# Graph attention layer, then top-2 mixture-of-experts feed-forward, with residuals and normalisation

A Trainium2 kernel in raw Bass, and a series of changes to it. Each change is traced through the code, then its result is given.

The kernel pipelines 16 batches through `slots`: in slot s each engine works on several batches at once, with `at(k)` naming batch s + k, and slots 4 to 13 run inside a `Fori` loop. The tensor engine forms projections, scores and masked sums in PSUM, the scalar engine evaluates relu, exponentials and copies, the vector engine builds masks, values and top-2 routing, and the pool engine adds halves and residuals and scatters rows to DRAM by expert. Each softmax weight is factored into exponentials of its two scores, one pair for positive logits and one for the rest, selected by `G` and `adjn`. After the slots, 71 blocks of 256 rows pass through the expert layers, and a final loop combines the two expert outputs per token. Semaphores order the engines against each other: on most of them each batch adds a fixed number of increments, and waits name batch number times that number plus an offset.

## The inputs

The reference program's inputs, by name, type and shape:

~~~text
x: float32 [16, 512, 128]
adj: int32 [16, 512, 512]
L0_gnn_W: float32 [128, 128]
L0_gnn_a: float32 [4, 64]
L0_ffn_Wg: float32 [8, 128]
L0_ffn_bg: float32 [8]
L0_ffn_W1: float32 [8, 512, 128]
L0_ffn_b1: float32 [8, 512]
L0_ffn_W2: float32 [8, 128, 512]
L0_ffn_b2: float32 [8, 128]
~~~

## The kernel

This version passes the check below. Parts that the changes do not touch are left out, as marked.

~~~python
from contextlib import ExitStack
import concourse.bass as bass
from concourse import mybir
ALU = mybir.AluOpType
ACT = mybir.ActivationFunctionType
AX = mybir.AxisListType
F32 = mybir.dt.float32
BF16 = mybir.dt.bfloat16
FP16 = mybir.dt.float16
I32 = mybir.dt.int32
P = 128
NB = 16
N = 512
D = 128
NT = N // P
H = 4
HD = D // H
E = 8
HID = 512
NC = HID // P
TOK = NB * N
TILES = TOK // P
EPS = 1e-5
SLOPE = 0.2
SHIFT = 60.0
VW = 2 * (HD + 1)
BLK = 256
BT = BLK // P
CAP = TOK + BLK
BLOCKS = 2 * TOK // BLK + E - 1
TAB = BLOCKS + 1
XS_ROWS = E * CAP + BLK
ROW = D + 2
XSCALE = 1024.0
C_ID, C_TRI, C_SEL, C_MASK, C_REV, C_BASE, C_TOK, C_IOTA, C_HALF, C_ONE = range(10)
_W = [P, P, H * P, H, E, E, TILES, TAB, NT, P]
_O = [sum(_W[:k]) for k in range(len(_W))]
NCONST = sum(_W)
# ... lines 39 to 41 left out
    def put(k, v):
        c[:, _O[k]:_O[k] + _W[k]] = v
# ... lines 44 to 57 left out
    def __init__(self, base, i=None, unroll=2):
        self.p, self.q = base % 2, base % 4
        if i is None:
            self.n, self.h, self.f = base, base // 2, base // 4
        else:
            self.n, self.h = i * unroll + base, i * (unroll // 2) + base // 2
            self.f = i + base // 4
def ge(eng, sem, value):
    if isinstance(value, int) and value <= 0:
        return
    eng.wait_ge(sem, value)
def hold(eng, sem, value, turns):
    if isinstance(value, int) and value <= 0:
        return
    eng.wait_ge(sem, value)
    eng.sem_inc(turns, 1)
class Chain:
    def __init__(self, eng, sem, per, n):
        self.eng, self.sem, self.per, self.n, self.k = eng, sem, per, n, 0
    def did(self, ins):
        self.k += 1
        ins.then_inc(self.sem, 1)
    def now(self):
        return self.n * self.per + self.k
    def wait(self):
        self.eng.wait_ge(self.sem, self.now())
    def after(self, k):
        self.eng.wait_ge(self.sem, self.n * self.per + k)
FAR = 1e30
ACT_HEADS = H - 1
FILLS = ACT_HEADS * NT
LN_STEPS, S_STEPS, MX_STEPS, ARG_STEPS, X_STEPS, ATT_STEPS, RT_STEPS = 8, 4, 2, 6, 4, 4, 24
RT_SEL, RT_DM = 13, 14
def build(nc, x, adj, W, a, Wg, bg, W1, b1, W2, b2, const, out):
    with ExitStack() as ctx:
        def sb(name, shape, dt=F32):
            return ctx.enter_context(nc.sbuf_tensor(name, shape, dt))
        def ps(name, shape, dt=F32):
            return ctx.enter_context(nc.psum_tensor(name, shape, dt))
        def sem(name):
            return ctx.enter_context(nc.semaphore(name))
        xs = nc.dram_tensor("expert_rows", [XS_ROWS, ROW], F32, kind="Internal").ap()
        ybuf = nc.dram_tensor("expert_out", [2 * TOK, D], F32, kind="Internal").ap()
        cst = sb("cst", [P, NCONST])
        def C(k, rows=P):
            return cst[0:rows, _O[k]:_O[k] + _W[k]]
# ... lines 104 to 115 left out
        G = sb("G", [P, 2, H, NT, N], BF16)
# ... lines 117 to 131 left out
        V = sb("V", [P, 2, 2, NT, H, VW])
        V3 = sb("V3", [P, 2, NT, H, VW], BF16)
        T = sb("T", [P, NT, H, 2, HD + 1])
# ... lines 135 to 147 left out
        OH = sb("OH", [P, 2, NT, E])
# ... lines 149 to 153 left out
        PR = sb("PR", [P, 2, TILES])
# ... lines 155 to 161 left out
        WT = sb("WT", [P, D])
# ... lines 163 to 197 left out
        TR = bank[4]
        HP = bank[5]
        MS = bank[7]
        AD = bank[4][:, :].bitcast(BF16).rearrange("p (a n) -> p a n", a=2)
# ... lines 202 to 226 left out
        S = {n: sem(n) for n in names.split()}
# ... lines 228 to 237 left out
        XSPLIT = 3 * NT
        SMALL = 8
        def slots(eng, body, last, first=-1):
            for s in range(first, 4):
                body(lambda k, s=s: Batch(s + k) if 0 <= s + k < NB else None)
            with eng.Fori(0, 5) as i:
                for u in range(2):
                    body(lambda k, u=u: Batch(4 + u + k, i))
            for s in range(14, last + 1):
                body(lambda k, s=s: Batch(s + k) if 0 <= s + k < NB else None)
        def blocks(eng, body):
            for k in range(4):
                body(Batch(k))
            with eng.Fori(0, BLOCKS // 4 - 1) as i:
                for k in range(4):
                    body(Batch(4 + k, i, 4))
            for k in range(BLOCKS // 4 * 4, BLOCKS):
                body(Batch(k))
        def steps(eng, body):
            def fixed(s):
                return lambda k: Batch(s + k) if 0 <= s + k < BLOCKS else None
# ... lines 259 to 267 left out
        def _(sp):
            sp.dma_start(cst[:, :], const).then_inc(S["ld_const"], 16)
            sp.dma_start(Wr[:, :], W).then_inc(S["ld_small"], 16)
            for k in range(2):
                for h in range(H):
                    lo = HD * (1 - k)
                    sp.dma_start(acol[HD * h:HD * (h + 1), k:k + 1],
                                 a[h:h + 1, lo:lo + HD].rearrange("h d -> d h")).then_inc(S["ld_small"], 16)
            sp.dma_start(Wgr[:, :], Wg).then_inc(S["ld_small"], 16)
            sp.dma_start(b1r[:, :], b1.rearrange("e (c p) -> (e c) p", p=P)).then_inc(S["ld_small"], 16)
# ... lines 278 to 280 left out
            def load_adj(B):
                ge(sp, S["adj_cast"], B.n - 1)
                sp.dma_start(adji[:, B.p], adjd[bass.ds(B.n, 1)].rearrange("b p t m -> p (b t) m")) \
                  .then_inc(ld_adj[B.p], 16)
# ... lines 285 to 297 left out
            sp.wait_ge(S["pads_ready"], 16 * (E + 1))
            sp.wait_ge(scattered[0], 16 * 2 * NT * NB // 2)
            sp.wait_ge(scattered[1], 16 * 2 * NT * NB // 2)
            def load_rows(B):
                ge(sp, S["bt_ready"], B.n - 3)
                ge(sp, S["bidx_steps"], B.n * 2 - 6)
                r = sp.value_load(tab[0:1, 0, bass.ds(B.n, 1)], min_val=0, max_val=E * CAP)
                sp.dma_start(xb[:, B.q], xs[bass.ds(r, BLK), :].rearrange("(t p) w -> p t w", p=P)) \
                  .then_inc(ld_rows[B.q], 16)
# ... lines 307 to 309 left out
            def load_y(n, q, k):
                ge(sp, stored[k], q * 16)
                for c in range(2):
                    sp.dma_start(yin[:, k, c], yd[:, c, bass.ds(n * NT, NT), :]).then_inc(ld_y[k], 16)
# ... lines 314 to 321 left out
        def _(pool):
            def rstd(name, mv, rs, B, ready):
                hold(pool, ready, B.n * LN_STEPS + LN_STEPS, S["pool_turns"])
                c = Chain(pool, S[name], 2, B.n)
                c.did(pool.tensor_scalar(rs[:, :], mv[:, :, 1], 1.0, EPS, ALU.mult, ALU.add))
                hold(pool, S[name], c.now(), S["pool_turns"])
                c.did(pool.tensor_tensor(rs[:, :], rs[:, :], C(C_HALF), ALU.pow))
            def scatter(Z, js):
                if js[0] == 0:
                    hold(pool, S["rt_steps"], Z.n * RT_STEPS + RT_STEPS, S["pool_turns"])
                    hold(pool, S["hi_ready"], Z.n + 1, S["pool_turns"])
                    hold(pool, S["lo_ready"], Z.n + 1, S["pool_turns"])
                for j in js:
                    for k in range(2):
                        pool.indirect_dma_start(
                            xs, bass.IndirectOffsetOnAxis(ap=idx[:, Z.p, k, j:j + 1], axis=0),
                            rowt[:, Z.p, j, :], None).then_inc(scattered[Z.p], 16)
            def residual(R, half):
                ts = slice(2 * half, 2 * half + 2)
                hold(pool, S["t_steps"], R.n * NT + 2 * half + 2, S["pool_turns"])
                pool.tensor_tensor(T[:, ts, :, 0, :], T[:, ts, :, 0, :], T[:, ts, :, 1, :], ALU.add) \
                    .then_inc(S["sum_ready"], 1)
            def add(R, half):
                hold(pool, S["att_steps"], R.n * ATT_STEPS + 2 * half + 2, S["pool_turns"])
                xh = xr[:, bass.ds(R.n * NT + 2 * half, 2), :]
                pool.tensor_tensor(xh, xh, att[:, 2 * half:2 * half + 2, :], ALU.add).then_inc(S["x1_ready"], 1)
            def body(at):
                L, M, R, Q, Z = at(2), at(0), at(-1), at(-2), at(-3)
                if Q:
                    add(Q, 1)
                if Z:
                    scatter(Z, [0])
                if Q:
                    hold(pool, S["xn2_ready"], Q.n * NT, S["pool_turns"])
                    hold(pool, S["nb2_ready"], Q.n, S["pool_turns"])
                    rstd("rstd2", mv2, rs2, Q, S["ln2"])
                if M:
                    hold(pool, S["v_steps"], M.n * X_STEPS + X_STEPS, S["pool_turns"])
                    hold(pool, S["o_ready"], (M.n - 1) * NT, S["pool_turns"])
                    pool.tensor_tensor(V[:, M.p, 1].rearrange("p t h v -> p (t h v)"),
                                       V[:, M.p, 0].rearrange("p t h v -> p (t h v)"),
                                       Vhi[:, M.p, 0].rearrange("p t h v -> p (t h v)"), ALU.subtract) \
                        .then_inc(S["rest_ready"], 1)
                if Z:
                    scatter(Z, [1])
                if R:
                    residual(R, 0)
                if Z:
                    scatter(Z, [2])
                if R:
                    add(R, 0)
                if L:
                    hold(pool, S["xn_ready"], L.n * NT, S["pool_turns"])
                    hold(pool, S["nb1_ready"], L.n, S["pool_turns"])
                    rstd("rstd1", mv1, rs1, L, S["ln1"])
                if Z:
                    scatter(Z, [3])
                if R:
                    residual(R, 1)
            hold(pool, S["ld_const"], 16, S["pool_turns"])
            pool.dma_start(b2b[:, :, :].rearrange("p e d -> p (e d)"),
                           b2.rearrange("e d -> (e d)").partition_broadcast(P)).then_inc(S["small_ready"], 16)
            pool.dma_start(bgb[:, :], bg.partition_broadcast(P)).then_inc(S["small_ready"], 16)
            slots(pool, body, 18, -2)
            def send(B):
# ... lines 387 to 395 left out
        def _(act):
            act.wait_ge(S["scale_ready"], 1)
            for u in range(2 * E):
                act.wait_ge(S["w_pe"], u + 1)
                dst = W1h[:, 0, u, :] if u < E else W2h[:, 0, u - E, :, :].rearrange("p c d -> p (c d)")
                act.activation(dst, bank[u % 4][:, :], ACT.Copy,
                               scale=sc[:, 3:4] if u < E else sc[:, 7:8]).then_inc(S["w_act"], 1)
            def relu(M, ks):
                for k in ks:
                    h, mt = k // NT, k % NT
                    act.wait_ge(S["z_ready"], M.n * FILLS + k + 1)
                    if k == 0:
                        act.wait_ge(S["s_steps"], M.n * S_STEPS + S_STEPS)
                        ge(act, S["o_ready"], (M.n - 1) * NT)
                    act.activation(G[:, M.p, h, mt, :], zb[k % 2][:, :], ACT.Relu,
                                   bias=s2c[:, M.p, mt, h:h + 1]).then_inc(S["z_used"], 1)
            def normalise(dst, src, rs, nb, ready):
                for j in range(NT):
                    act.activation(dst[:, j, :], src[:, j, :], ACT.Identity, bias=nb[:, j:j + 1],
                                   scale=rs[:, j:j + 1]).then_inc(ready, 1)
            def body(at):
                F, M, Q = at(1), at(0), at(-2)
                if F:
                    act.wait_ge(S["nb1_ready"], F.n + 1)
                    ge(act, S["xT_ready"], F.n)
                    normalise(xn, xr[:, bass.ds(F.n * NT, NT), :], rs1, nb1, S["xn_ready"])
                if M:
                    relu(M, [0, 1])
                    act.wait_ge(S["arg_steps"], M.n * ARG_STEPS + ARG_STEPS)
                    ge(act, S["t_steps"], (M.n - 1) * NT)
                    act.activation(Ex[:, M.p], arg[:, :, :, :], ACT.Exp).then_inc(S["exp_ready"], 1)
                if F:
                    act.wait_ge(S["xT_ready"], F.n + 1)
                    ge(act, S["h_ready"], F.n)
                    act.activation(xnT[:, :], TR[:, :], ACT.Copy).then_inc(S["xnT_ready"], 1)
                if M:
                    relu(M, [2, 3])
                if Q:
                    act.wait_ge(S["nb2_ready"], Q.n + 1)
# ... lines 435 to 445 left out
                if F:
# ... lines 447 to 449 left out
                    ge(act, S["mx_steps"], (F.n - 1) * MX_STEPS)
                    act.activation(rows[:, F.p, :], rowp, ACT.Copy).then_inc(S["rows_ready"], 1)
                if M:
                    relu(M, [6])
# ... lines 454 to 458 left out
                for g in range(2):
                    if M:
                        relu(M, [7 + g])
                    if F:
                        act.wait_ge(S["awayT_ready"], F.n * 2 + g + 1)
                        if g == 0:
                            ge(act, S["z_ready"], (F.n - 1) * FILLS)
                            ge(act, S["gh_ready"], (F.n - 1) * NT)
                            ge(act, S["adjn_ready"], F.n - 1)
                        act.activation(thr[:, F.p, 2 * g:2 * g + 2, :], AD[:, :, 0:N], ACT.Copy) \
                           .then_inc(S["thr_ready"], 1)
                if M:
                    relu(M, [9, 10])
                if Q:
                    act.wait_ge(S["rt_steps"], Q.n * RT_STEPS + RT_DM)
                    act.activation(ed[:, :], dm[:, :], ACT.Exp).then_inc(S["ed_ready"], 1)
                if M:
                    relu(M, [11])
            slots(act, body, 17)
            def hidden(at):
                X, U = at(2), at(1)
                if X:
                    act.wait_ge(S["bt_ready"], X.n + 1)
                    ge(act, S["up_ready"], (X.n - 1) * NC)
                    act.activation(xt[:, X.p], XTp[X.p], ACT.Copy).then_inc(S["xt_ready"], 1)
                if U:
                    ge(act, S["split_steps"], (U.n - 1) * 2)
                    ex = act.value_load(tab[0:1, 1, bass.ds(U.n, 1)], min_val=0, max_val=E - 1)
                    for c in range(NC):
                        if c % 2 == 0:
                            act.wait_ge(S["up_ready"], U.n * NC + c + 2)
                        act.activation(h32[:, U.p, c, :], Up[U.p][c // 2][:, (c % 2) * BLK:(c % 2 + 1) * BLK],
                                       ACT.Relu, bias=b1s[:, bass.ds(ex * NC + c, 1)], scale=sc[:, 10:11]) \
                           .then_inc(S["hid_ready"], 1)
            act.wait_ge(S["tab_ready"], 1)
            steps(act, hidden)
            def store(n, q, k):
                act.wait_ge(S["final_ready"], n * NT + NT)
                act.dma_start(outd[:, bass.ds(n * NT, NT), :], yin[:, k, 1]).then_inc(stored[k], 16)
# ... lines 498 to 503 left out
        def _(dve):
# ... lines 505 to 557 left out
            for u in range(2 * E):
# ... lines 559 to 561 left out
                dve.scalar_tensor_tensor(part[1], bank[u % 4][:, :], sc[:, 3:4] if u < E else sc[:, 7:8],
                                         part[0], ALU.mult, ALU.subtract).then_inc(S["w_dve"], 1)
            def stats(c, src, bs, mv, js):
                for j in js:
                    c.did(dve.bn_stats(bs[:, j, :], src[:, j, :]))
                hold(dve, c.sem, c.now(), S["dve_turns"])
                for j in js:
                    c.did(dve.bn_aggr(mv[:, j, :], bs[:, j, :]))
            def shift(nb, mv, rs, rstd_ready, nb_ready, used, B):
                dve.wait_ge(rstd_ready, B.n * 2 + 2)
                ge(dve, used, B.n * NT)
                dve.scalar_tensor_tensor(nb[:, :], mv[:, :, 0], -1.0, rs[:, :], ALU.mult, ALU.mult).then_inc(nb_ready, 1)
            def mask(M, mt):
                dve.wait_ge(S["bc_ready"], M.n + 1)
                if mt == 0:
                    dve.wait_ge(S["thr_ready"], M.n * 2 + 2)
                    dve.wait_ge(S["s_steps"], M.n * S_STEPS + S_STEPS)
                    ge(dve, S["o_ready"], (M.n - 1) * NT)
                dve.scalar_tensor_tensor(G[:, M.p, H - 1, mt, :], hb[:, :], s2c[:, M.p, mt, H - 1:H],
                                         thr[:, M.p, mt, :], ALU.add, ALU.is_gt).then_inc(S["gh_ready"], 1)
            def binary(M, h):
                dve.wait_ge(S["z_used"], M.n * FILLS + (h + 1) * NT)
                g = G[:, M.p, h].rearrange("p t n -> p (t n)")
                dve.tensor_scalar(g, g, 0.0, None, ALU.is_gt).then_inc(S["g_ready"], 1)
            def scaled_sums(R, nt):
                dve.wait_ge(S["o_ready"], R.n * NT + nt + 1)
                if nt == 0:
                    dve.wait_ge(S["exp_ready"], R.n + 1)
                ge(dve, S["sum_ready"], R.n * 2 - 1 + nt // 2)
                ge(dve, S["att_steps"], R.n * ATT_STEPS)
                f = Ex[:, R.p, 2:4, nt, :].rearrange("p q h -> p h q").unsqueeze(3).to_broadcast([P, H, 2, HD + 1])
                dve.tensor_tensor(T[:, nt], Ob[nt % 2][:, 0:H * VW].rearrange("p (h q v) -> p h q v", q=2, v=HD + 1),
                                  f, ALU.mult).then_inc(S["t_steps"], 1)
            def attention(R, half):
                c = Chain(dve, S["att_steps"], ATT_STEPS, R.n)
                c.k = 2 * half
                ts = slice(2 * half, 2 * half + 2)
                dve.wait_ge(S["sum_ready"], R.n * 2 + half + 1)
                ge(dve, S["x1_ready"], R.n * 2)
                c.did(dve.reciprocal(rec[:, ts, :], T[:, ts, :, 0, HD]))
                c.wait()
                c.did(dve.tensor_tensor(
                    att[:, ts, :].rearrange("p t (h d) -> p t h d", d=HD), T[:, ts, :, 0, 0:HD],
                    rec[:, ts, :].unsqueeze(3).to_broadcast([P, 2, H, HD]), ALU.mult))
            def stats2(B, js):
                c = Chain(dve, S["ln2"], LN_STEPS, B.n)
                c.k = 2 * js[0]
                stats(c, xr[:, bass.ds(B.n * NT, NT), :], bs2, mv2, js)
            rev = C(C_REV).unsqueeze(1).to_broadcast([P, NT, E])
            def body(at):
                L, F, M, R, Q, Z = at(2), at(1), at(0), at(-1), at(-2), at(-3)
                if M:
                    ac = Chain(dve, S["arg_steps"], ARG_STEPS, M.n)
                    dve.wait_ge(S["S_ready"], M.n + 1)
                    ge(dve, S["exp_ready"], M.n)
                    Sb = Sp.unsqueeze(1).to_broadcast([P, NT, H])
                    s2, s1 = s3[:, :, 0, 0:H], s3[:, :, 0, H:2 * H]
                    ac.did(dve.scalar_tensor_tensor(arg[:, 0], s2, SHIFT, Sb, ALU.add, ALU.subtract))
                    ac.did(dve.tensor_tensor(zt[:, :, :], s1, Sb, ALU.add))
                    ac.wait()
                    ac.did(dve.scalar_tensor_tensor(Mt[:, :, :], zt[:, :, :], SLOPE, zt[:, :, :], ALU.mult, ALU.max))
                    ac.did(dve.tensor_scalar(arg[:, 1], arg[:, 0], SLOPE, (1 - SLOPE) * SHIFT, ALU.mult, ALU.add))
                    ac.after(3)
                    ac.did(dve.tensor_tensor(arg[:, 2], zt[:, :, :], Mt[:, :, :], ALU.subtract))
                    ac.did(dve.scalar_tensor_tensor(arg[:, 3], zt[:, :, :], SLOPE, Mt[:, :, :], ALU.mult, ALU.subtract))
                if Q:
                    attention(Q, 1)
                if Z:
                    rt = Chain(dve, S["rt_steps"], RT_STEPS, Z.n)
                    rt.k = RT_DM
                    dve.wait_ge(S["ed_ready"], Z.n + 1)
                    rt.did(dve.tensor_scalar(den[:, :], ed[:, :], 1.0, None, ALU.add))
                    dve.wait_ge(S["rank_ready"], Z.n + 1)
                    rt.did(dve.tensor_tensor(pos[:, :, :], rkp, carry[:, :].unsqueeze(1).to_broadcast([P, NT, E]),
                                             ALU.add))
                    rt.after(RT_DM + 1)
                    rt.did(dve.reciprocal(PR[:, 0, bass.ds(Z.n * NT, NT)], den[:, :]))
                    rt.after(RT_DM + 2)
                    rt.did(dve.tensor_tensor(carry[:, :], totp, carry[:, :], ALU.add))
                    rt.did(dve.tensor_tensor(prod[:, :, :, :], OH[:, :, :, :],
                                             pos[:, :, :].unsqueeze(1).to_broadcast([P, 2, NT, E]), ALU.mult))
                    rt.after(RT_DM + 3)
                    rt.did(dve.tensor_tensor(PR[:, 1, bass.ds(Z.n * NT, NT)], ed[:, :],
                                             PR[:, 0, bass.ds(Z.n * NT, NT)], ALU.mult))
                    rt.after(RT_DM + 5)
                    rt.did(dve.tensor_reduce(slotf[:, :, :], prod[:, :, :, :], AX.X, ALU.add))
                    ge(dve, scattered[Z.p], Z.h * 16 * 2 * NT)
                    rt.did(dve.tensor_copy(rowt[:, Z.p, :, D + 1], v01[:, 0, :]))
                    rt.did(dve.tensor_copy(rowt[:, Z.p, :, D], C(C_TOK)[:, bass.ds(Z.n * NT, NT)]))
                    rt.after(RT_DM + 7)
                    rt.did(dve.tensor_copy(idx[:, Z.p], slotf[:, :, :]))
                    assert rt.k == RT_STEPS
                if M:
                    mask(M, 0)
                    vc = Chain(dve, S["v_steps"], X_STEPS, M.n)
                    dve.wait_ge(S["exp_ready"], M.n + 1)
                    ge(dve, S["rest_ready"], M.n - 1)
                    h3 = HP[:, :].rearrange("p (g d) -> p g d", d=HD)
                    Vg = V[:, M.p, 0].rearrange("p t h v -> p (t h) v")
                    eB = Ex[:, M.p, 0].rearrange("p t h -> p (t h)")
                    eD = Ex[:, M.p, 1].rearrange("p t h -> p (t h)")
                    vc.did(dve.tensor_tensor(Vg[:, :, 0:HD], h3, eB.unsqueeze(2).to_broadcast([P, NT * H, HD]), ALU.mult))
                    vc.did(dve.scalar_tensor_tensor(Vg[:, :, HD + 1:2 * HD + 1], h3, -1.0,
                                                    eD.unsqueeze(2).to_broadcast([P, NT * H, HD]), ALU.mult, ALU.mult))
                    vc.did(dve.tensor_copy(Vg[:, :, HD], eB))
                    vc.did(dve.tensor_scalar(Vg[:, :, 2 * HD + 1], eD, -1.0, None, ALU.mult))
                if Q:
                    rt = Chain(dve, S["rt_steps"], RT_STEPS, Q.n)
                    dve.wait_ge(S["x1_ready"], Q.n * 2 + 2)
                    stats2(Q, [2, 3])
                if F:
                    dve.wait_ge(ld_adj[F.p], F.h * 16 + 16)
                    ge(dve, S["awayT_ready"], F.n * 2)
                    dve.tensor_scalar(away[:, :, :], adji[:, F.p], 0.0, FAR, ALU.is_equal, ALU.mult) \
                       .then_inc(S["adj_cast"], 1)
                if Q:
                    shift(nb2, mv2, rs2, S["rstd2"], S["nb2_ready"], S["xn2_ready"], Q)
                if M:
                    dve.wait_ge(S["thr_ready"], M.n * 2 + 2)
                    ge(dve, S["o_ready"], (M.n - 1) * NT)
                    dve.tensor_scalar(adjn[:, M.p], thr[:, M.p], 1.0, -1.0, ALU.is_lt, ALU.mult) \
                       .then_inc(S["adjn_ready"], 1)
                    mask(M, 1)
                if R:
                    scaled_sums(R, 0)
                if F:
# ... lines 688 to 693 left out
                    st.after(1)
                    st.did(dve.tensor_tensor(s3[:, :, 1, :], s3[:, :, 0, :], s3hi[:, :, 0, :], ALU.subtract))
                    st.wait()
                    st.did(dve.tensor_tensor(s3[:, :, 2, :], s3[:, :, 1, :], s3hi[:, :, 1, :], ALU.subtract))
                if M:
                    binary(M, 0)
                    mask(M, 2)
                    mask(M, 3)
                if R:
                    scaled_sums(R, 1)
                if Q:
                    dve.wait_ge(S["gate_ready"], Q.n + 1)
                    rt.did(dve.tensor_tensor(g8[:, :, :], gp, bgb[:, :].unsqueeze(1).to_broadcast([P, NT, E]), ALU.add))
                if F:
                    mc = Chain(dve, S["mx_steps"], MX_STEPS, F.n)
                    dve.wait_ge(S["rows_ready"], F.n + 1)
                    mc.did(dve.tensor_reduce(mx[:, :], rows[0:H, F.p, :], AX.X, ALU.max))
                if Q:
                    rt.wait()
                    rt.did(dve.tensor_reduce(m01[:, 0, :], g8[:, :, :], AX.X, ALU.max))
                if M:
                    dve.wait_ge(S["rest_ready"], M.n + 1)
                    dve.tensor_tensor(V3[:, M.p].rearrange("p t h v -> p (t h v)"),
                                      V[:, M.p, 1].rearrange("p t h v -> p (t h v)"),
                                      Vhi[:, M.p, 1].rearrange("p t h v -> p (t h v)"), ALU.subtract) \
                       .then_inc(S["part3_ready"], 1)
                if Q:
# ... lines 721 to 777 left out
                if R:
                    dve.wait_ge(S["x1_ready"], R.n * 2 + 1)
                    if Q:
                        dve.wait_ge(S["nb2_ready"], Q.n + 1)
                    stats2(R, [0, 1])
                if Q:
                    rt.wait()
                    rt.did(dve.tensor_tensor(OH[:, 1], rev, v01[:, 1, :].unsqueeze(2).to_broadcast([P, NT, E]),
                                             ALU.is_equal))
                    rt.wait()
                    ge(dve, S["rank_ready"], Q.n)
                    rt.did(dve.tensor_tensor(sel[:, :, :], OH[:, 0], OH[:, 1], ALU.add))
                    assert rt.k == RT_SEL
                    ge(dve, S["ed_ready"], Q.n)
                    rt.did(dve.tensor_tensor(dm[:, :], m01[:, 1, :], m01[:, 0, :], ALU.subtract))
                    assert rt.k == RT_DM
                if R:
                    scaled_sums(R, 3)
                if M:
                    binary(M, 2)
            dve.wait_ge(S["small_ready"], 32)
            slots(dve, body, 18, -2)
            t = Chain(dve, S["tab_steps"], 0, 0)
            dve.wait_ge(S["rt_steps"], NB * RT_STEPS)
            def step(ins):
                t.did(ins)
                t.wait()
            step(dve.tensor_copy(cnti[:, 0, :], carry[:, :]))
            step(dve.tensor_tensor(cnt[:, 0, :], carry[:, :], C(C_BASE), ALU.subtract))
            step(dve.tensor_scalar(cnti[:, 1, :], cnt[:, 0, :], float(BLK - 1), None, ALU.add))
            step(dve.tensor_scalar(cnti[:, 1, :], cnti[:, 1, :], BLK.bit_length() - 1, None, ALU.arith_shift_right))
            step(dve.tensor_copy(cnt[:, 1, :], cnti[:, 1, :]))
            cur = 1
            for d in (1, 2, 4):
                step(dve.tensor_copy(cnt[:, cur + 1, 0:d], cnt[:, cur, 0:d]))
                step(dve.tensor_tensor(cnt[:, cur + 1, d:E], cnt[:, cur, d:E], cnt[:, cur, 0:E - d], ALU.add))
                cur += 1
            ends = cnt[:, cur, :].unsqueeze(1).to_broadcast([P, TAB, E])
# ... lines 816 to 827 left out
            def split(U):
                dve.wait_ge(S["hid_ready"], U.n * NC + NC)
                ge(dve, S["down_ready"], U.n - 1)
                c = Chain(dve, S["split_steps"], 2, U.n)
                c.did(dve.tensor_copy(hp[:, U.p, 0], h32[:, U.p]))
                c.wait()
                c.did(dve.tensor_tensor(hp[:, U.p, 1], h32[:, U.p], hp[:, U.p, 0], ALU.subtract))
            def work(at):
                X, U, Y = at(2), at(1), at(0)
# ... lines 837 to 846 left out
                if Y:
# ... lines 848 to 850 left out
                    dve.scalar_tensor_tensor(ysb[:, Y.q], Yp[Y.p], sc[:, 11:12],
                                             b2b[:, bass.ds(ex, 1), :].to_broadcast([P, BT, D]),
                                             ALU.mult, ALU.add).then_inc(S["y_ready"], 1)
            steps(dve, work)
            def final(n, q, k):
                dve.wait_ge(ld_y[k], q * 32 + 32)
                for j in range(NT):
                    xt1 = xr[:, bass.ds(n * NT + j, 1), :].rearrange("p a d -> p (a d)")
                    dve.scalar_tensor_tensor(xt1, yin[:, k, 0, j, :], PR[:, 0, bass.ds(n * NT + j, 1)], xt1,
                                             ALU.mult, ALU.add).then_inc(S["o1_steps"], 1)
                for j in range(NT):
                    xt1 = xr[:, bass.ds(n * NT + j, 1), :].rearrange("p a d -> p (a d)")
                    dve.wait_ge(S["o1_steps"], n * NT + j + 1)
                    dve.scalar_tensor_tensor(yin[:, k, 1, j, :], yin[:, k, 1, j, :], PR[:, 1, bass.ds(n * NT + j, 1)],
                                             xt1, ALU.mult, ALU.add).then_inc(S["final_ready"], 1)
            with dve.Fori(0, 4) as q:
                for k in range(4):
                    final(q * 4 + k, q, k)
        @block.tensor
        def _(pe):
# ... lines 871 to 893 left out
            def broadcast(M):
                pe.wait_ge(S["rows_ready"], M.n + 1)
                ge(pe, S["gh_ready"], M.n * NT)
                mm(hb[:, :], selb[:, (H - 1) * P:H * P], rows[:, M.p, :], start=True, stop=True) \
                    .then_inc(S["bc_ready"], 1)
# ... lines 899 to 906 left out
            def sums(R, nt, part):
                o = Ob[nt % 2][:, 0:H * VW].rearrange("p (h v) -> p h v", v=VW)
                if part == 0:
                    ge(pe, S["t_steps"], R.n * NT + nt - 1)
                    if nt == 0:
                        pe.wait_ge(S["part3_ready"], R.n + 1)
                        pe.wait_ge(S["adjn_ready"], R.n + 1)
                    for mt in range(NT):
                        for q in range(3):
                            v = V3[:, R.p, mt] if q == 2 else Vhi[:, R.p, q, mt]
                            mm(o[:, :, HD + 1:VW], adjn[:, R.p, mt, nt * P:(nt + 1) * P], v[:, :, HD + 1:VW],
                               start=(mt == 0 and q == 0), stop=False, skip_group_check=True)
                    return
                h = (part + H - 2) % H
                if nt == 0:
                    if h == H - 1:
                        pe.wait_ge(S["gh_ready"], R.n * NT + NT)
                    else:
                        pe.wait_ge(S["g_ready"], R.n * ACT_HEADS + h + 1)
                for mt in range(NT):
                    for q in range(3):
                        v = V3[:, R.p, mt] if q == 2 else Vhi[:, R.p, q, mt]
                        last = mm(o[:, h, :], G[:, R.p, h, mt, nt * P:(nt + 1) * P], v[:, h, :],
                                  start=False, stop=(part == H and mt == NT - 1 and q == 2), skip_group_check=True)
                if part == H:
                    last.then_inc(S["o_ready"], 1)
            def transpose_rows(F, M):
                if F:
                    pe.wait_ge(S["xn_ready"], F.n * NT + NT)
                    if M:
                        pe.wait_ge(S["arg_steps"], M.n * ARG_STEPS + 2)
                    for j in range(NT):
                        last = pe.transpose(TR[:, j * P:(j + 1) * P], xn[:, j, :], ident)
                    last.then_inc(S["xT_ready"], 1)
            def transpose_rows2(F, Q):
                if Q:
                    pe.wait_ge(S["xn2_ready"], Q.n * NT + NT)
                    if F:
                        pe.wait_ge(S["xnT_ready"], F.n + 1)
                    for j in range(NT):
                        last = pe.transpose(TR[:, j * P:(j + 1) * P], xn2[:, j, :], ident)
                    last.then_inc(S["x2T_ready"], 1)
            def products(F, Z, M):
                if F:
                    pe.wait_ge(S["xnT_ready"], F.n + 1)
                    if M:
                        pe.wait_ge(S["v_steps"], M.n * X_STEPS + X_STEPS)
                    if Z:
                        pe.wait_ge(S["rt_steps"], Z.n * RT_STEPS + RT_STEPS)
                    for j in range(NT):
                        mm(HP[:, j * P:(j + 1) * P], xnT[:, j * P:(j + 1) * P], Wr[:, :], start=True, stop=True)
                        last = mm(s12p[:, j, :], xnT[:, j * P:(j + 1) * P], Wa[:, :], start=True, stop=True)
                    last.then_inc(S["h_ready"], 1)
            def gate(Q):
                if Q:
                    pe.wait_ge(S["xn2T_ready"], Q.n + 1)
                    for j in range(NT):
                        last = mm(gp[:, j, :], xn2T[:, j * P:(j + 1) * P], WgT[:, :], start=True, stop=True)
                    last.then_inc(S["gate_ready"], 1)
            def transpose_s(F):
                if F:
                    pe.wait_ge(S["s_steps"], F.n * S_STEPS + S_STEPS)
                    for j in range(NT):
                        last = pe.transpose(rowp[:, j * P:(j + 1) * P],
                                            s3hi[:, j].rearrange("p q c -> p (q c)"), identb[:, :])
                    last.then_inc(S["sT_ready"], 1)
            def largest(F):
                if F:
                    pe.wait_ge(S["mx_steps"], F.n * MX_STEPS + MX_STEPS)
                    pe.wait_ge(S["thr_ready"], F.n * 2 + 2)
                    mm(Sp, C(C_ONE, H), diag[:, :], start=True, stop=True).then_inc(S["S_ready"], 1)
            def transpose_away(F, Q, g):
                if F:
                    if g == 0:
                        pe.wait_ge(S["adj_cast"], F.n + 1)
                        pe.wait_ge(S["xnT_ready"], F.n + 1)
                        if Q:
                            pe.wait_ge(S["rt_steps"], Q.n * RT_STEPS + 1)
                    else:
                        pe.wait_ge(S["thr_ready"], F.n * 2 + 1)
                    for mt in (2 * g, 2 * g + 1):
                        for nt in range(NT):
                            last = pe.transpose(AD[:, mt % 2, nt * P:(nt + 1) * P],
                                                away[:, nt, mt * P:(mt + 1) * P], identb[:, :])
                    last.then_inc(S["awayT_ready"], 1)
            def ranks(Q, F):
                if Q:
                    pe.wait_ge(S["rt_steps"], Q.n * RT_STEPS + RT_SEL)
                    if F:
                        pe.wait_ge(S["rows_ready"], F.n + 1)
                    mm(rkp, trib[:, :], sel[:, :, :], start=True, stop=False, skip_group_check=True)
                    for j in range(NT - 1):
                        mm(rkp[:, j + 1:NT, :], onesb[:, :], sel[:, j:j + 1, :].to_broadcast([P, NT - 1 - j, E]),
                           start=False, stop=(j == NT - 2), skip_group_check=True)
                    for j in range(NT):
                        last = mm(totp, onesb[:, :], sel[:, j, :], start=(j == 0), stop=(j == NT - 1),
                                  skip_group_check=True)
                    last.then_inc(S["rank_ready"], 1)
            def body(at):
                F, M, R, Q, Z = at(1), at(0), at(-1), at(-2), at(-3)
                if M:
                    broadcast(M)
                k = 0
                for nt in range(NT):
                    for part in range(H + 1):
                        if M and part % 2 == 0:
                            fill(M, k)
                            k += 1
                        if R:
                            sums(R, nt, part)
                        done = nt * (H + 1) + part
                        if done == 2:
                            transpose_rows(F, M)
                        if done == 6:
                            products(F, Z, M)
                        if done == 7:
                            transpose_rows2(F, Q)
                        if done == 9:
                            transpose_s(F)
                        if done == 10:
                            gate(Q)
                        if done == 12:
                            transpose_away(F, Q, 0)
                        if done == 14:
                            transpose_away(F, Q, 1)
                        if done == 16:
                            largest(F)
                        if done == 19:
                            ranks(Q, F)
            slots(pe, body, 17)
            def layers(at):
                X, U, Y = at(2), at(1), at(0)
                if X:
                    pe.wait_ge(ld_rows[X.q], X.f * 16 + 16)
                    ge(pe, S["xt_ready"], X.n - 1)
                    xv = xb[:, X.q, :, 0:D].bitcast(FP16).rearrange("p t (q d) -> p t q d", q=2)
                    for q in range(2):
                        for t in range(BT):
                            last = pe.transpose(XTp[X.p][:, q, t * P:(t + 1) * P], xv[:, t, q, :], identh[:, :])
                    last.then_inc(S["bt_ready"], 1)
                if Y:
                    ey = pe.value_load(tab[0:1, 1, bass.ds(Y.n, 1)], min_val=0, max_val=E - 1)
                if U:
                    pe.wait_ge(S["xt_ready"], U.n + 1)
                    ge(pe, S["hid_ready"], (U.n - 1) * NC)
                    ex = pe.value_load(tab[0:1, 1, bass.ds(U.n, 1)], min_val=0, max_val=E - 1)
                    for c in range(NC):
                        o = Up[U.p][c // 2][:, (c % 2) * BLK:(c % 2 + 1) * BLK]
                        for n, (wq, xq) in enumerate(((0, 0), (0, 1), (1, 0))):
                            w = W1h[:, wq, bass.ds(ex, 1), c * P:(c + 1) * P].rearrange("p e h -> p (e h)")
                            last = mm(o, w, xt[:, U.p, xq, :], start=(n == 0), stop=(n == 2))
                        last.then_inc(S["up_ready"], 1)
                if Y:
                    pe.wait_ge(S["split_steps"], Y.n * 2 + 2)
                    ge(pe, S["y_ready"], Y.n - 1)
                    for t in range(BT):
                        for c in range(NC):
                            for n, (hq, wq) in enumerate(((0, 0), (0, 1), (1, 0))):
                                w = W2h[:, wq, bass.ds(ey, 1), c, :].rearrange("p e d -> p (e d)")
                                last = mm(Yp[Y.p][:, t, :], hp[:, Y.p, hq, c, t * P:(t + 1) * P], w,
                                          start=(c == 0 and n == 0), stop=(c == NC - 1 and n == 2))
                    last.then_inc(S["down_ready"], 1)
            pe.wait_ge(S["tab_ready"], 1)
            steps(pe, layers)
_INS = ["x", "adj", "L0_gnn_W", "L0_gnn_a", "L0_ffn_Wg", "L0_ffn_bg", "L0_ffn_W1", "L0_ffn_b1", "L0_ffn_W2", "L0_ffn_b2"]
def kernel(**inputs):
# ... lines 1073 to 1077 left out
    for name in _INS:
        arr = np.ascontiguousarray(inputs[name])
        arrays[f"in_{name}"] = arr
        args.append(nc.dram_tensor(f"in_{name}", arr.shape, mybir.dt.from_np(arr.dtype), kind="ExternalInput").ap())
    arrays["in_const"] = constants(np)
    args.append(nc.dram_tensor("in_const", (P, NCONST), F32, kind="ExternalInput").ap())
    args.append(nc.dram_tensor("out_0", (NB, N, D), F32, kind="ExternalOutput").ap())
# ... lines 1085 to 1088 left out
~~~

## The check

Each version is built for the chip and then run in the instruction-level simulator with its race detector on. The run must end, and the outputs must be finite and agree with the reference within bounds. A version can fail by a data race (a PSUM bank conflict among them), a semaphore race, a deadlock, NaN or inf, wrong values, a read of memory that it has not written, or a refusal by the build. The simulator fills memory that was never written with NaN and refuses most reads of bytes that still belong to an earlier tile.

## Change 1, to the kernel above

~~~diff
--- before.py
+++ after.py
@@ -339,7 +339,7 @@
             def residual(R, half):
                 ts = slice(2 * half, 2 * half + 2)
                 hold(pool, S["t_steps"], R.n * NT + 2 * half + 2, S["pool_turns"])
-                pool.tensor_tensor(T[:, ts, :, 0, :], T[:, ts, :, 0, :], T[:, ts, :, 1, :], ALU.add) \
+                pool.tensor_tensor(T[:, ts, :, 0, :], T[:, ts, :, 0, :], T[:, ts, :, 1, :], ALU.subtract) \
                     .then_inc(S["sum_ready"], 1)
             def add(R, half):
                 hold(pool, S["att_steps"], R.n * ATT_STEPS + 2 * half + 2, S["pool_turns"])
~~~

The change makes residual subtract T[:, ts, :, 1, :] from T[:, ts, :, 0, :] on the pool engine where it added the two. Two things are to be checked: whether the sign that V's second half and adjn together give T[:, ts, :, 1, :] in sums is the one a subtraction needs, and whether T[:, ts, :, 0, HD] is still the full softmax denominator when attention takes its reciprocal.

V's second half is written with `-1.0`: it holds -eD times `h3`, and its last column is -eD. `adjn` comes from `1.0, -1.0, ALU.is_lt, ALU.mult` on thr, so it is -1 on an edge, where thr is 0, and 0 where thr is FAR. Part 0 of `sums` therefore puts (-1)(-eD) = +eD per edge into `o[:, :, HD + 1:VW]`. Parts 1 to 4 add G times V, which contributes -eD where G is 1. For head 3, `mask` sets G only on edges with a positive logit. What remains is plus the eD sum over the other edges, and `scaled_sums` multiplies it by an exponential, so T[:, ts, :, 1, :] is that share with a plus sign. A subtraction would need it with a minus sign.

In column HD, call the positive-logit share a and the rest b. `residual` now leaves a - b there. `attention` takes its reciprocal and multiplies the features A - B by it, giving (A - B)/(a - b) in place of (A + B)/(a + b). With a = 0.51 and b = 0.49 the divisor is 0.02 instead of 1.00. Rows with both kinds of edge are wrong, and near-equal shares make them huge; `add` carries them into xr.

Verdict: it gives wrong values.

Result: the version gave wrong values.

~~~text
output 0 (16, 512, 128): relative error 8.655e+01 (under 2e-2 is asked for); farthest at (11, 415, 60): 33885.03515625 for -0.23676565289497375
~~~

## Change 2, to the kernel above

~~~diff
--- before.py
+++ after.py
@@ -86,7 +86,7 @@
 FAR = 1e30
 ACT_HEADS = H - 1
 FILLS = ACT_HEADS * NT
-LN_STEPS, S_STEPS, MX_STEPS, ARG_STEPS, X_STEPS, ATT_STEPS, RT_STEPS = 8, 4, 2, 6, 4, 4, 24
+LN_STEPS, S_STEPS, MX_STEPS, ARG_STEPS, X_STEPS, ATT_STEPS, RT_STEPS = 8, 4, 2, 6, 2, 4, 24
 RT_SEL, RT_DM = 13, 14
 def build(nc, x, adj, W, a, Wg, bg, W1, b1, W2, b2, const, out):
     with ExitStack() as ctx:
@@ -339,7 +339,7 @@
             def residual(R, half):
                 ts = slice(2 * half, 2 * half + 2)
                 hold(pool, S["t_steps"], R.n * NT + 2 * half + 2, S["pool_turns"])
-                pool.tensor_tensor(T[:, ts, :, 0, :], T[:, ts, :, 0, :], T[:, ts, :, 1, :], ALU.add) \
+                pool.tensor_tensor(T[:, ts, :, 0, :], T[:, ts, :, 0, :], T[:, ts, :, 1, :], ALU.subtract) \
                     .then_inc(S["sum_ready"], 1)
             def add(R, half):
                 hold(pool, S["att_steps"], R.n * ATT_STEPS + 2 * half + 2, S["pool_turns"])
@@ -414,11 +414,14 @@
                     act.activation(dst[:, j, :], src[:, j, :], ACT.Identity, bias=nb[:, j:j + 1],
                                    scale=rs[:, j:j + 1]).then_inc(ready, 1)
             def body(at):
-                F, M, Q = at(1), at(0), at(-2)
+                F, M, Q, Z = at(1), at(0), at(-2), at(-3)
                 if F:
                     act.wait_ge(S["nb1_ready"], F.n + 1)
                     ge(act, S["xT_ready"], F.n)
                     normalise(xn, xr[:, bass.ds(F.n * NT, NT), :], rs1, nb1, S["xn_ready"])
+                if Z:
+                    act.wait_ge(S["rt_steps"], Z.n * RT_STEPS + RT_DM)
+                    act.activation(ed[:, :], dm[:, :], ACT.Exp).then_inc(S["ed_ready"], 1)
                 if M:
                     relu(M, [0, 1])
                     act.wait_ge(S["arg_steps"], M.n * ARG_STEPS + ARG_STEPS)
@@ -468,13 +471,8 @@
                         act.activation(thr[:, F.p, 2 * g:2 * g + 2, :], AD[:, :, 0:N], ACT.Copy) \
                            .then_inc(S["thr_ready"], 1)
                 if M:
-                    relu(M, [9, 10])
-                if Q:
-                    act.wait_ge(S["rt_steps"], Q.n * RT_STEPS + RT_DM)
-                    act.activation(ed[:, :], dm[:, :], ACT.Exp).then_inc(S["ed_ready"], 1)
-                if M:
-                    relu(M, [11])
-            slots(act, body, 17)
+                    relu(M, [9, 10, 11])
+            slots(act, body, 18)
             def hidden(at):
                 X, U = at(2), at(1)
                 if X:
@@ -624,8 +622,25 @@
                     ac.after(3)
                     ac.did(dve.tensor_tensor(arg[:, 2], zt[:, :, :], Mt[:, :, :], ALU.subtract))
                     ac.did(dve.scalar_tensor_tensor(arg[:, 3], zt[:, :, :], SLOPE, Mt[:, :, :], ALU.mult, ALU.subtract))
+                if R:
+                    binary(R, 2)
                 if Q:
                     attention(Q, 1)
+                if M:
+                    mask(M, 0)
+                if Q:
+                    dve.wait_ge(S["x1_ready"], Q.n * 2 + 2)
+                    stats2(Q, [2, 3])
+                if M:
+                    vc = Chain(dve, S["v_steps"], X_STEPS, M.n)
+                    dve.wait_ge(S["exp_ready"], M.n + 1)
+                    ge(dve, S["rest_ready"], M.n - 1)
+                    h3 = HP[:, :].rearrange("p (g d) -> p g d", d=HD)
+                    Vg = V[:, M.p, 0].rearrange("p t h (q v) -> p (t h) q v", q=2)
+                    e = Ex[:, M.p, 0:2].rearrange("p q t h -> p (t h) q")
+                    vc.did(dve.tensor_tensor(Vg[:, :, :, 0:HD], h3.unsqueeze(2).to_broadcast([P, NT * H, 2, HD]),
+                                             e.unsqueeze(3).to_broadcast([P, NT * H, 2, HD]), ALU.mult))
+                    vc.did(dve.tensor_copy(Vg[:, :, :, HD], e))
                 if Z:
                     rt = Chain(dve, S["rt_steps"], RT_STEPS, Z.n)
                     rt.k = RT_DM
@@ -651,24 +666,6 @@
                     rt.after(RT_DM + 7)
                     rt.did(dve.tensor_copy(idx[:, Z.p], slotf[:, :, :]))
                     assert rt.k == RT_STEPS
-                if M:
-                    mask(M, 0)
-                    vc = Chain(dve, S["v_steps"], X_STEPS, M.n)
-                    dve.wait_ge(S["exp_ready"], M.n + 1)
-                    ge(dve, S["rest_ready"], M.n - 1)
-                    h3 = HP[:, :].rearrange("p (g d) -> p g d", d=HD)
-                    Vg = V[:, M.p, 0].rearrange("p t h v -> p (t h) v")
-                    eB = Ex[:, M.p, 0].rearrange("p t h -> p (t h)")
-                    eD = Ex[:, M.p, 1].rearrange("p t h -> p (t h)")
-                    vc.did(dve.tensor_tensor(Vg[:, :, 0:HD], h3, eB.unsqueeze(2).to_broadcast([P, NT * H, HD]), ALU.mult))
-                    vc.did(dve.scalar_tensor_tensor(Vg[:, :, HD + 1:2 * HD + 1], h3, -1.0,
-                                                    eD.unsqueeze(2).to_broadcast([P, NT * H, HD]), ALU.mult, ALU.mult))
-                    vc.did(dve.tensor_copy(Vg[:, :, HD], eB))
-                    vc.did(dve.tensor_scalar(Vg[:, :, 2 * HD + 1], eD, -1.0, None, ALU.mult))
-                if Q:
-                    rt = Chain(dve, S["rt_steps"], RT_STEPS, Q.n)
-                    dve.wait_ge(S["x1_ready"], Q.n * 2 + 2)
-                    stats2(Q, [2, 3])
                 if F:
                     dve.wait_ge(ld_adj[F.p], F.h * 16 + 16)
                     ge(dve, S["awayT_ready"], F.n * 2)
@@ -702,6 +699,7 @@
                 if R:
                     scaled_sums(R, 1)
                 if Q:
+                    rt = Chain(dve, S["rt_steps"], RT_STEPS, Q.n)
                     dve.wait_ge(S["gate_ready"], Q.n + 1)
                     rt.did(dve.tensor_tensor(g8[:, :, :], gp, bgb[:, :].unsqueeze(1).to_broadcast([P, NT, E]), ALU.add))
                 if F:
@@ -793,8 +791,6 @@
                     assert rt.k == RT_DM
                 if R:
                     scaled_sums(R, 3)
-                if M:
-                    binary(M, 2)
             dve.wait_ge(S["small_ready"], 32)
             slots(dve, body, 18, -2)
             t = Chain(dve, S["tab_steps"], 0, 0)
@@ -952,7 +948,7 @@
                     if M:
                         pe.wait_ge(S["v_steps"], M.n * X_STEPS + X_STEPS)
                     if Z:
-                        pe.wait_ge(S["rt_steps"], Z.n * RT_STEPS + RT_STEPS)
+                        pe.wait_ge(S["rt_steps"], Z.n * RT_STEPS + RT_DM + 4)
                     for j in range(NT):
                         mm(HP[:, j * P:(j + 1) * P], xnT[:, j * P:(j + 1) * P], Wr[:, :], start=True, stop=True)
                         last = mm(s12p[:, j, :], xnT[:, j * P:(j + 1) * P], Wa[:, :], start=True, stop=True)
~~~

The change builds V in two unnegated steps, subtracts in residual, moves the ed exponential and binary for head 2 into the next slot and the Z routing steps behind the V steps, and shortens a wait in products. Two things are to be checked: whether the signs of V, adjn and residual together give the reference sum, and whether RT_DM + 4 steps of rt_steps cover every read of rkp and totp before products overwrites their bank.

`e` views Ex[:, M.p, 0:2] with q last, so the two V steps, matching X_STEPS = 2, write +eB and +eD halves with eB and eD in column HD of each. `adjn` is -1 on an edge. Part 0 of `sums` gives minus the eD sum over edges, and parts 1 to 4 add +eD where G is 1. The second half is minus the sum over the remaining edges, so `ALU.subtract` in `residual` adds that share, denominator column included.

For Z, `rt.k` starts at 14. Step 15 is den, 16 is pos, which reads rkp, 17 the reciprocal, and 18 the carry, which reads totp. `rt.after(RT_DM + 2)` stands before step 18, and the Trainium skill's PSUM page makes this queue strict FIFO with updates fired on completion. A count of Z.n * 24 + 18 means both reads are over; steps 19 to 24 of the block name neither tile.

The moved exponential waits for Z.n * 24 + 14, reached one slot earlier when the batch was Q, and slot 18 serves batch 15. `binary(R, 2)` still precedes `binary(M, 0)`, so g_ready targets keep their meaning. In this slot the V and Z steps behind it need from the tensor engine the broadcast and fills 0 and 1, all issued before `products` at done 6; rank_ready for Z comes from the slot before.

Verdict: it passes the check.

Result: the version passed the check.

## Change 3, on top of change 2

~~~diff
--- before.py
+++ after.py
@@ -985,11 +985,10 @@
                             last = pe.transpose(AD[:, mt % 2, nt * P:(nt + 1) * P],
                                                 away[:, nt, mt * P:(mt + 1) * P], identb[:, :])
                     last.then_inc(S["awayT_ready"], 1)
-            def ranks(Q, F):
-                if Q:
-                    pe.wait_ge(S["rt_steps"], Q.n * RT_STEPS + RT_SEL)
-                    if F:
-                        pe.wait_ge(S["rows_ready"], F.n + 1)
+            def ranks(Z):
+                if Z:
+                    pe.wait_ge(S["rt_steps"], Z.n * RT_STEPS + RT_SEL)
+                    pe.wait_ge(S["rows_ready"], min(Z.n + 4, NB) if isinstance(Z.n, int) else Z.n + 4)
                     mm(rkp, trib[:, :], sel[:, :, :], start=True, stop=False, skip_group_check=True)
                     for j in range(NT - 1):
                         mm(rkp[:, j + 1:NT, :], onesb[:, :], sel[:, j:j + 1, :].to_broadcast([P, NT - 1 - j, E]),
@@ -1011,6 +1010,8 @@
                         if R:
                             sums(R, nt, part)
                         done = nt * (H + 1) + part
+                        if done == 1:
+                            ranks(Z)
                         if done == 2:
                             transpose_rows(F, M)
                         if done == 6:
@@ -1027,9 +1028,7 @@
                             transpose_away(F, Q, 1)
                         if done == 16:
                             largest(F)
-                        if done == 19:
-                            ranks(Q, F)
-            slots(pe, body, 17)
+            slots(pe, body, 18)
             def layers(at):
                 X, U, Y = at(2), at(1), at(0)
                 if X:
~~~

The change moves ranks on the tensor engine to the following slot, at done == 1 for Z, with a rows_ready target of Z.n + 4 capped at NB, and runs one more slot. Two things are to be checked: whether that target covers the last read of rowp before rkp and totp are written, and whether rank_ready arrives without a circular wait among ranks, the vector engine's Z steps and products.

In slot s, Z.n is s - 3 and F.n is s + 1. `transpose_s` writes rowp at done == 9, so up to slot 15 the newest rowp at done == 1 is batch s, from slot s - 1. The scalar engine's copy of it into rows is increment s + 1 of rows_ready, and Z.n + 4 = s + 1. In the `Fori`, Z.n is 1 to 10 and the target ends at 14. Slots 14 to 18 use 15, 16, 16, 16, 16; at 16 all NB copies are done.

`ranks` also waits for Z.n * 24 + 13, the sel step issued in slot s - 1 when the batch was Q. The vector engine's Z steps wait for rank_ready and stand behind the V steps, which wait for exp_ready of M. That Exp follows `relu(M, [0, 1])`, hence fills 0 and 1, issued at done 0 and 2. Head 2's sum at done 4 needs `binary(R, 2)`, which precedes the V steps. `products`, waiting for v_steps and Z.n * 24 + 18, comes only at done 6, so everything those steps need from the tensor queue lies ahead of it. Slot 18 reaches Z = 15.

Verdict: it passes the check.

Result: the version passed the check.
